# A change to a kernel

A Trainium2 kernel in raw Bass. Each change is traced through the code before it is run; then its result is given, and at the end why.

## The inputs

From the reference program:

~~~python
kernel_name = 'mk_decoder_preln_d1_seqx_r8_b1de40'
~~~

The reference program's inputs, by name, type and shape:

~~~text
x: float32 [4, 256, 256]
ctx_2048: float32 [4, 256, 256]
L0_attn_w_attn: float32 [256, 384]
L0_attn_w_proj: float32 [256, 256]
L0_attn_norm_w: float32 [256]
L0_xattn_q_w: float32 [256, 256]
L0_xattn_q_b: float32 [256]
L0_xattn_k_w: float32 [256, 256]
L0_xattn_k_b: float32 [256]
L0_xattn_v_w: float32 [256, 256]
L0_xattn_v_b: float32 [256]
L0_xattn_k_img_w: float32 [256, 256]
L0_xattn_k_img_b: float32 [256]
L0_xattn_v_img_w: float32 [256, 256]
L0_xattn_v_img_b: float32 [256]
L0_xattn_o_w: float32 [256, 256]
L0_xattn_o_b: float32 [256]
L0_xattn_norm_q_w: float32 [256]
L0_xattn_norm_k_w: float32 [256]
L0_xattn_norm_k_img_w: float32 [256]
L0_ffn_gate_weight: float32 [8, 256]
L0_ffn_gate_up_weights: float32 [8, 352, 256]
L0_ffn_down_weights: float32 [8, 256, 176]
L0_ffn_shared_gate_up: float32 [704, 256]
L0_ffn_shared_down: float32 [256, 352]
~~~

## The kernel

This version passes the check below. Parts that the changes do not touch are left out, as marked.

~~~python
from contextlib import ExitStack
import concourse.bass as bass
from concourse import mybir
ALU = mybir.AluOpType
ACT = mybir.ActivationFunctionType
AX = mybir.AxisListType
F32 = mybir.dt.float32
F32R = mybir.dt.float32r
BF16 = mybir.dt.bfloat16
U32 = mybir.dt.uint32
P = 128
B, S, D = 4, 256, 256
TT = S // P
KC = D // P
NH, HD, NKV = 16, 16, 4
GQ = NH // NKV
QKV = D + 2 * NKV * HD
E, F, FS = 8, 176, 352
FT = E * F + FS
NCH = -(-FT // P)
FLAST = FT - (NCH - 1) * P
NEC = E * F // P
# ... lines 23 to 27 left out
VW = 32
Q_BIAS, K_BIAS, V_BIAS, O_BIAS, Q_NORM, K_NORM, A_NORM = range(7)
class Signal:
    def __init__(self, sem, per):
        self.sem, self.per = sem, per
    def __call__(self, it, k):
        return self.sem, it * self.per + k
class Ring:
    def __init__(self, banks, ready, uses, wrap=True):
        self.banks, self.ready_sem, self.total = banks, ready, len(uses)
        self.place, last = {}, [None] * len(banks)
        for i, (key, reader) in enumerate(uses):
            b = i % len(banks)
            self.place[key] = [i, b, last[b]]
            last[b] = reader
        for key, reader in uses[:len(banks)]:
            if self.place[key][2] is None and wrap:
                self.place[key][2] = last[self.place[key][1]] + (-1,)
    def bank(self, key):
        return self.banks[self.place[key][1]]
    def ready(self, it, key):
        return self.ready_sem, it * self.total + self.place[key][0] + 1
    def wait_free(self, pe, it, key):
        if self.place[key][2] is None:
            return
        signal, k, *before = self.place[key][2]
        if before:
            if isinstance(it, int) and it == 0:
                return
            k -= signal.per
        pe.wait_ge(*signal(it, k))
# ... lines 59 to 78 stand in the diff
assert all(plan.count("F") == NCH + LAG for plan in PLAN.values()) and PLAN["vector"].count("r") == NR
HEAD = ["ln0s", "ln0n", "ctx", "ln0_T", "qkv", "self_split"]
ATTN = [st for st in PLAN["tensor"] if st[-1] not in "F+-"]
CHUNKS = [NCH - 1] + list(range(NEC, NCH - 1)) + list(range(NEC))
def build(nc, a):
# ... lines 84 to 87 left out
    with ExitStack() as ctx:
        def sb(name, shape, dt=F32):
            return ctx.enter_context(nc.sbuf_tensor(name, shape, dt))
        def sem(name):
            return ctx.enter_context(nc.semaphore(name))
# ... lines 93 to 95 left out
        wp = [sb("wp_" + s, [P, KC, D], F32R) for s in "hl"]
        wq = [sb("wq_" + s, [P, KC, D], F32R) for s in "hl"]
        wkv = [sb("wkv_" + s, [P, KC, 2 * D], F32R) for s in "hl"]
        wo = [sb("wo_" + s, [P, KC, D], F32R) for s in "hl"]
        wg = [sb("wg_" + s, [P, KC, GW], F32R) for s in "hl"]
        wu = [sb("wu_" + s, [P, KC, FT], F32R) for s in "hl"]
        wd = [sb("wd_" + s, [P, NCH, D], F32R) for s in "hl"]
        STAGE = 896
        stage = sb("stage", [P, 2, STAGE])
        rows = sb("rows", [P, 7, D])
        rope_c = sb("rope_c", [P, TT, HD])
        rope_s = sb("rope_s", [P, TT, HD])
        ident = sb("ident", [P, P])
# ... lines 109 to 116 left out
        x_in, x1, x2 = (sb(n, [P, TT, D]) for n in ("x_in", "x1", "x2"))
        xn = sb("xn", [P, TT, D])
        xT = [sb("xT_" + s, [P, KC, S], F32R) for s in "hl"]
        fT = [sb("fT_" + s, [P, KC, S], F32R) for s in "hl"]
        ctxT = sb("ctxT", [P, KC, S])
        cT = [sb("cT_" + s, [P, KC, S], F32R) for s in "hl"]
# ... lines 123 to 130 stand in the diff
        QT = sb("QT", [P, NH, S], BF16)
        KT_s = sb("KT_s", [P, NKV, S], BF16)
        KT_x = sb("KT_x", [P, NH, S], BF16)
        V_s = sb("V_s", [P, TT, NKV, VW])
        V_x = sb("V_x", [P, TT, NH, VW])
        mx = sb("mx", [P, NH, 3])
        nmx, nmr = sb("nmx", [P, TT, NH]), sb("nmr", [P, TT, NH])
# ... lines 138 to 144 stand in the diff
        cpT = stage[0:3 * E, 0, 2 * S:2 * S + P].bitcast(BF16)
        flat = stage[:].rearrange("p a n -> p (a n)")
        cb = flat[:, 3 * S:7 * S].rearrange("p (n s) -> p n s", n=2)
        act_p = [sb("act_" + s, [P, 2, S], F32R) for s in "hl"]
        gt = sb("gt", [P, 6, TT, E])
# ... lines 150 to 152 left out
        bank = [ctx.enter_context(nc.psum_tensor(f"bank{i}", [P, 512], F32)) for i in range(8)]
# ... lines 154 to 159 left out
        ln_stats, ln_mv, ln_ve, ln_rstd, xn_ready, xh_ready, xl_ready = (
            [sig(f"ln{k}_{n}", 1) for k in range(3)] for n in ("stats", "mv", "ve", "rstd", "xn_ready", "high_ready", "low_ready"))
        rope_parts, rot_ready, v_self, v_ctx = sig("rope_parts", TT), sig("rot_ready", TT), sig("v_self", TT), sig("v_ctx", TT)
        high_ready, rest_ready, middle_ready, low_ready = ({w: sig(f"{w}_{n}_ready", TT) for w in ("q", "k", "ck", "xq")}
                                                           for n in ("high", "rest", "middle", "low"))
        QT_ready, KTs_ready, KTx_ready = sig("QT_ready", 8), sig("KTs_ready", 1), sig("KTx_ready", 4)
        RMS = ["ctx_kv", "self_proj", "xq"]
# ... lines 167 to 169 left out
        exp_ready, oT_ready = sig("exp_ready", 2 * NH), sig("oT_ready", 8)
        rden_ready, y_ready, yh_ready, yl_ready = sig("rden_ready", 4), sig("y_ready", 4), sig("yh_ready", 2), sig("yl_ready", 2)
        res_ready, x1_ready, x2_ready = sig("res_ready", 2), sig("x1_ready", 1), sig("x2_ready", 1)
        tanh_ready, fa_ready, fb_ready = (sig(n, NCH) for n in ("tanh_ready", "fa_ready", "fb_ready"))
        fc_ready, cb_ready = sig("fc_ready", NEC), sig("cb_ready", (NEC + 1) // 2)
        ah_ready, al_ready, down_done = (sig(n, NCH) for n in ("ah_ready", "al_ready", "down_done"))
        lgT_ready, gate_step, gate_exp = sig("lgT_ready", 1), sig("gate_step", 14), sig("gate_exp", 1)
        cp_ready, cpT_ready, x3_ready, out_done = sig("cp_ready", 1), sig("cpT_ready", 1), sig("x3_ready", 1), sig("out_done", 16)
        g_readers = {"ln1_T": [(xl_ready[1], 1)], "ctx_kv": [(v_ctx, t + 1) for t in range(TT)],
# ... lines 179 to 186 stand in the diff
                for g in range(4):
                    g_readers[f"{name}{kind}{g}"] = [(signal, k * NH + 4 * g + j + 1) for j in range(4)]
        G = T = Ring(bank[0:4], sem("g_ready"), [((st, i), r) for st in ATTN for i, r in enumerate(g_readers.get(st, ()))])
        O = Ring([bank[4]], sem("pv_ready"),
# ... lines 191 to 197 stand in the diff
            if n == 1:
                f_uses.append((("router", 1), (gate_step, 2)))
            if n == 3:
                f_uses.append((("router", 2), (cpT_ready, 1)))
            if c < NEC and c % 2 == 0:
                f_uses.append((("cb", c // 2), (cb_ready, c // 2 + 1)))
        FR = Ring([bank[5], bank[6]], sem("f_ready"), f_uses, wrap=False)
        pieces = [(by_row_chunk("w_attn"), wqkv[0][:], wqkv[1][:]),
                  (by_row_chunk("k_img_w"), wkv[0][:, :, 0:D], wkv[1][:, :, 0:D]),
                  (by_row_chunk("v_img_w"), wkv[0][:, :, D:], wkv[1][:, :, D:]),
# ... lines 208 to 214 left out
                    pieces.append((a[name][c * P:(c + 1) * P, s0:s1].unsqueeze(1), w[0][:, c:c + 1, s0:s1], w[1][:, c:c + 1, s0:s1]))
        for c0 in range(0, NCH - 1, 3):
            c1 = min(c0 + 3, NCH - 1)
            pieces.append((a["wd"][c0 * P:c1 * P, :].rearrange("(c p) n -> p c n", p=P), wd[0][:, c0:c1], wd[1][:, c0:c1]))
# ... lines 219 to 225 stand in the diff
        def staged(n):
            rows_, c, w = pieces[n][1].shape
            assert c * w <= STAGE
            return stage[0:rows_, n % 2, 0:c * w].rearrange("p (c n) -> p c n", c=c)
# ... lines 230 to 232 left out
        CUT = {"q": (lambda t: heads(rot[:, t, 0:NH * HD]), stack, NH, QPOS),
               "k": (lambda t: heads(rot[:, t, NH * HD:]), stack_k, NKV, KPOS),
               "ck": (lambda t: heads(kn[:, t]), stack, NH, KPOS),
               "xq": (lambda t: heads(res[:, t]), stack, NH, QPOS)}
        def blocks(which, t):
            return CUT[which][1][:, t].rearrange("p h (r c) -> p h r c", c=HD)
        def cut_rest(e, engine, which, it):
            src, _, nh, (hpos, mpos, lpos) = CUT[which]
            for t in range(TT):
                e.wait_ge(*high_ready[which](it, t + 1))
                engine.tensor_tensor(src(t), src(t), blocks(which, t)[:, :, hpos][:, :, 0], ALU.subtract).then_inc(rest_ready[which].sem, 1)
            for t in range(TT):
                e.wait_ge(*middle_ready[which](it, t + 1))
                engine.tensor_tensor(blocks(which, t)[:, :, lpos], src(t), blocks(which, t)[:, :, mpos][:, :, 0], ALU.subtract)\
                    .then_inc(low_ready[which].sem, 1)
        def two(ap):
            return ap.rearrange("p (c n) -> p c n", c=2)
        def first(it):
            return isinstance(it, int) and it == 0
        def run(plan, it, steps, ffn_steps, attn=True, ffn=True, head=True, after=None):
            for i, st in enumerate(plan):
                name = st.rstrip("0123456789+-")
                if name == "F":
                    if ffn and ffn_steps:
                        ffn_steps(it - 1, plan[:i].count("F"))
# ... lines 258 to 273 left out
        def program(e, plan, steps, ffn_steps, after=None):
# ... lines 275 to 284 left out
        block = ctx.enter_context(nc.Block())
        @block.sync
        def _(sp):
# ... lines 288 to 293 left out
            for dst, name in ((ident, "ident"), (rope_c, "rope_c"), (rope_s, "rope_s"), (identb, "identb")):
# ... lines 295 to 310 left out
        def _(e):
            A = nc.scalar
            def weight(n):
                e.wait_ge(w_loaded[n % 2], 16 * (n // 2 + 1))
                A.copy(pieces[n][1], staged(n)).then_inc(wh_ready, 1)
            def context_high(it):
                e.wait_ge(*ctx_loaded(it, 16))
                A.copy(cT[0][:], ctxT[:]).then_inc(ch_ready.sem, 1)
            def x_load(it):
                e.wait_ge(*x1_ready(it - 1, 1))
                e.dma_start(x_in[:], x_v[it]).then_inc(x_loaded.sem, 16)
            def ctx_load(it):
# ... lines 323 to 325 left out
            def ln(k):
                ring = (H, G, R)[k]
                def step(it):
                    e.wait_ge(*ring.ready(it, (f"ln{k}_T", 0)))
                    dst = fT[0] if k == 2 else xT[0]
                    A.copy(dst[:], two(ring.bank((f"ln{k}_T", 0))[:])).then_inc(xh_ready[k].sem, 1)
                return step
            def cut(which, it, source_ready):
                src, _, nh, (hpos, mpos, _) = CUT[which]
                e.wait_ge(*source_ready)
                for t in range(TT):
                    A.copy(blocks(which, t)[:, :, hpos], src(t).unsqueeze(2).to_broadcast([P, nh, 3, HD])).then_inc(high_ready[which].sem, 1)
                for t in range(TT):
                    e.wait_ge(*rest_ready[which](it, t + 1))
# ... lines 340 to 350 stand in the diff
            def sumsq(st, src, ready):
                r = RMS.index(st)
                def step(it):
                    e.wait_ge(*ready(it))
                    for t in range(TT):
                        ins = A.activation(rot2[:, t, 0:D // 2].bitcast(BF16), src(t), ACT.Square, scale=D ** -0.5, accum_out=ssq[:, r, t:t + 1])
                    ins.then_inc(ssq_ready.sem, 1)
                return step
            def exps(kind, width):
                st = kind + "_attn"
                def step(it, g):
                    for j in range(4):
                        key = (f"{st}{g}", j)
                        n = 4 * g + j + (NH if kind == "x" else 0)
                        e.wait_ge(*T.ready(it, key))
                        groups = max((n - PSLOTS) // 4 + 1, 0)
                        e.wait_ge(O.ready_sem, it * O.total + groups)
                        A.activation(prob[:, n % PSLOTS, 0:width], T.bank(key)[:, 0:width], ACT.Exp, scale=HD ** -0.5)\
                            .then_inc(exp_ready.sem, 1)
                return step
            def place_maxima(k):
                def step(it):
                    e.wait_ge(*nmT_ready(it, k + 1))
                    for r in range(3):
# ... lines 375 to 384 stand in the diff
                     "ctx_split": ctx_split, "x_split": x_split,
                     "ctx_kv": sumsq("ctx_kv", lambda t: kn[:, t], lambda it: raw_ready(it, 1)),
                     "xq": sumsq("xq", lambda t: res[:, t], lambda it: raw_ready(it, 2)),
                     "self_proj": sumsq("self_proj", lambda t: G.bank(pb)[:, t * D:(t + 1) * D], lambda it: G.ready(it, pb)),
                     "self_nm": place_maxima(0), "x_nm": place_maxima(1), "self_attn": exps("self", S + P), "x_attn": exps("x", 2 * S), "self_y": y_high("self"), "x_y": y_high("x")}
            def ffn(it, n):
                if n < NCH:
                    r = P if CHUNKS[n] < NCH - 1 else FLAST
                    e.wait_ge(*FR.ready(it, ("gu", n)))
# ... lines 394 to 402 stand in the diff
                    if j >= 2:
                        e.wait_ge(*fc_ready(it, 2 * (j - 1)))
                    w = 2 * S if CHUNKS[n] + 1 < NEC else S
                    A.copy(cb[:, j % 2, 0:w], FR.bank(("cb", j))[:, 0:w]).then_inc(cb_ready.sem, 1)
                if 1 <= n <= NCH:
                    m = n - 1
                    c = CHUNKS[m]
                    r = P if c < NCH - 1 else FLAST
                    e.wait_ge(*(fc_ready(it, c + 1) if c < NEC else fb_ready(it, m + 1)))
# ... lines 412 to 417 stand in the diff
        def _(e):
            L = nc.gpsimd
            def weight(n):
                e.wait_ge(wh_ready, n + 1)
                L.tensor_tensor(pieces[n][2], staged(n), pieces[n][1], ALU.subtract).then_inc(wl_ready, 1)
            def context_low(it):
                e.wait_ge(*ch_ready(it, 1))
                L.tensor_tensor(cT[1][:], ctxT[:], cT[0][:], ALU.subtract).then_inc(cl_ready.sem, 1)
            def ln(k):
                def step(it):
                    e.wait_ge(*ln_mv[k](it, 1))
                    L.tensor_tensor(ve[:], mv[:, :, 1], eps[:, 0], ALU.add).then_inc(ln_ve[k].sem, 1)
                    e.wait_ge(*ln_ve[k](it, 1))
                    L.tensor_tensor(rstd[:], ve[:], neghalf[:], ALU.pow).then_inc(ln_rstd[k].sem, 1)
                return step
            def rms(st):
                r = RMS.index(st)
                def step(it):
                    e.wait_ge(*ssq_ready(it, r + 1))
                    L.tensor_tensor(ms[:, r], ssq[:, r], eps[:, 1], ALU.add).then_inc(ms_ready.sem, 1)
                    e.wait_ge(*ms_ready(it, r + 1))
# ... lines 439 to 445 stand in the diff
                    r = P if CHUNKS[m] < NCH - 1 else FLAST
                    e.wait_ge(*ah_ready(it, m + 1))
                    L.tensor_tensor(act_p[1][0:r, m % 2], act[0:r, m % 2], act_p[0][0:r, m % 2], ALU.subtract).then_inc(al_ready.sem, 1)
            L.memset(eps[:, 0], LN_EPS)
            L.memset(eps[:, 1], RMS_EPS)
            L.memset(neghalf[:], -0.5).then_inc(pool_const, 1)
# ... lines 452 to 455 left out
        def _(e):
# ... lines 457 to 475 left out
            def ln(k):
                src = (x_in, x1, x2)[k]
                def step(it):
                    e.wait_ge(*ln_rstd[k](it, 1))
                    for t in range(TT):
                        ins = V.tensor_scalar(xn[:, t], src[:, t], mv[:, t, 0:1], rstd[:, t:t + 1], ALU.subtract, ALU.mult)
                    ins.then_inc(xn_ready[k].sem, 1)
                return step
            def ln_low(k):
                ring = (H, G, R)[k]
                def step(it):
                    key = (f"ln{k}_T", 0)
                    e.wait_ge(*xh_ready[k](it, 1))
                    hl = fT if k == 2 else xT
                    V.tensor_tensor(hl[1][:], two(ring.bank(key)[:]), hl[0][:], ALU.subtract).then_inc(xl_ready[k].sem, 1)
                return step
            def qkv(it):
                pair = lambda ap, n: ap.rearrange("p (h c j) -> p h c j", c=HD // 2, j=2)
                n = NH + NKV
                for t in range(TT):
                    key = ("qkv", t)
                    e.wait_ge(*H.ready(it, key))
                    ps = H.bank(key)
                    qk = pair(ps[:, 0:n * HD], n)
                    cs = rope_c[:, t].rearrange("p (c j) -> p c j", j=2)
                    sn = rope_s[:, t].rearrange("p (c j) -> p c j", j=2)
                    V.tensor_tensor(heads(rot[:, t]), heads(ps[:, 0:n * HD]), rope_c[:, t].unsqueeze(1).to_broadcast([P, n, HD]), ALU.mult)
# ... lines 503 to 506 left out
                    V.tensor_copy(V_s[:, t, :, 0:HD], heads(ps[:, n * HD:QKV])).then_inc(v_self.sem, 1)
                    e.wait_ge(*rope_parts(it, t + 1))
                    V.tensor_tensor(rot[:, t], rot[:, t], rot2[:, t], ALU.add).then_inc(rot_ready.sem, 1)
            def ctx_kv(it):
                for t in range(TT):
                    key = ("ctx_kv", t)
                    e.wait_ge(*G.ready(it, key))
                    ps = G.bank(key)
                    ins = V.tensor_tensor(kn[:, t], ps[:, 0:D], rows[:, K_BIAS], ALU.add)
                    if t == TT - 1:
                        ins.then_inc(raw_ready.sem, 1)
                    V.tensor_tensor(V_x[:, t, :, 0:HD], heads(ps[:, D:]), heads(rows[:, V_BIAS]), ALU.add).then_inc(v_ctx.sem, 1)
            def norm(st, buf, row):
                r = RMS.index(st)
                def step(it):
                    e.wait_ge(*rms_ready(it, r + 1))
                    for t in range(TT):
                        ins = V.scalar_tensor_tensor(buf[:, t], buf[:, t], rrms[:, r, t:t + 1], rows[:, row], ALU.mult, ALU.mult)
                    ins.then_inc(normed.sem, 1)
                return step
            def evacuate(st, count, dst, ready):
                def step(it):
                    for i in range(count):
                        e.wait_ge(*G.ready(it, (st, i)))
                        out, signal = dst(i)
                        V.tensor_copy(out, G.bank((st, i))[0:SW, :].bitcast(BF16).rearrange("p (h s) -> p h s", s=S)).then_inc(signal.sem, 1)
                return step
            def row_max(kind):
                st = kind + "_max"
                def step(it, h):
                    key = (f"{st}{h // 4}", h % 4)
                    e.wait_ge(*T.ready(it, key))
                    ps = T.bank(key)
                    if kind == "self":
                        ins = V.tensor_reduce(mx[:, h], ps[:, 0:3 * P].rearrange("p (b k) -> p b k", k=P), AX.X, ALU.max)
                    else:
                        ins = V.tensor_reduce(mx[:, h, 0:TT], two(ps[:]), AX.X, ALU.max)
# ... lines 544 to 546 left out
                    k = 0 if kind == "self" else 1
                    e.wait_ge(*head_max(it, (k + 1) * NH))
                    if kind == "self":
# ... lines 550 to 556 left out
                    V.scalar_tensor_tensor(nmr[:], nmx[:], -1.0, nmp[:, :, 0], ALU.mult, ALU.subtract).then_inc(nm_step.sem, 1)
# ... lines 558 to 560 left out
                    V.tensor_tensor(nmp[:, :, 2], nmr[:], nmp[:, :, 1], ALU.subtract).then_inc(nmp_ready.sem, 1)
                return step
            def nm_out(kind):
                def step(it):
                    key = (kind + "_nm", 0)
                    e.wait_ge(*G.ready(it, key))
                    V.tensor_copy(nmT[:], G.bank(key)[0:3 * NH, 0:S]).then_inc(nmT_ready.sem, 1)
                return step
            def attn(kind):
                st = kind + "_attn"
                def step(it, after):
                    for g in ((), (0,), (1,), (2, 3))[after]:
                        e.wait_ge(*O.ready(it, (st, g)))
# ... lines 574 to 596 stand in the diff
                r = RMS.index("self_proj")
                e.wait_ge(*rms_ready(it, r + 1))
                for t in range(TT):
                    ins = V.scalar_tensor_tensor(res[:, t], G.bank(key)[:, t * D:(t + 1) * D], rrms[:, r, t:t + 1], rows[:, A_NORM],
                                                 ALU.mult, ALU.mult)
                ins.then_inc(res_ready.sem, 1)
                e.wait_ge(*res_ready(it, 1))
                V.tensor_tensor(x1[:], res[:], x_in[:], ALU.add).then_inc(x1_ready.sem, 1)
            def xq(it):
                key = ("xq", 0)
                e.wait_ge(*G.ready(it, key))
                V.tensor_tensor(res[:], two(G.bank(key)[:]), rows[:, Q_BIAS].unsqueeze(1).to_broadcast([P, TT, D]), ALU.add)\
                    .then_inc(raw_ready.sem, 1)
            def stored(it):
                carry(*out_done(it, 16))
            def x_proj(it):
                key = ("x_proj", 0)
                e.wait_ge(*R.ready(it, key))
                V.tensor_tensor(res[:], two(R.bank(key)[:]), rows[:, O_BIAS].unsqueeze(1).to_broadcast([P, TT, D]), ALU.add)\
                    .then_inc(res_ready.sem, 1)
                e.wait_ge(*res_ready(it, 2))
                V.tensor_tensor(x2[:], res[:], x1[:], ALU.add).then_inc(x2_ready.sem, 1)
# ... lines 619 to 625 stand in the diff
                     "x_T": evacuate("x_T", 4, lambda i: (QT[0:SW, 4 * i:4 * i + 4], QT_ready), None),
                     "self_max": row_max("self"), "x_max": row_max("x"), "self_attn": attn("self"), "x_attn": attn("x"),
                     "self_o": out_tokens("self"), "x_o": out_tokens("x"), "self_proj": self_proj, "xq": xq, "x_proj": x_proj, "stored": stored}
            def router(it, k):
                lg = FR.bank(("router", 1))[:, 0:TT * E].rearrange("p (t e) -> p t e", e=E)
                wide = lambda ap: ap.unsqueeze(2).to_broadcast([P, TT, E])
                if k == 0:
                    e.wait_ge(*FR.ready(it, ("router", 1)))
                elif k in (5, 6):
                    carry(*gate_step(it, k))
                else:
                    e.wait_ge(*gate_step(it, k))
                if k == 0:
                    ins = V.tensor_reduce(gm[:, 0], lg, AX.X, ALU.max)
                elif k == 1:
                    ins = V.tensor_tensor(gt[:, 0], lg, wide(gm[:, 0]), ALU.subtract)
                elif k == 2:
                    e.wait_ge(*gate_exp(it, 1))
                    ins = V.tensor_reduce(gm[:, 1], gt[:, 1], AX.X, ALU.add)
                elif k == 3:
                    ins = V.reciprocal(gm[:, 2], gm[:, 1])
                elif k == 4:
                    ins = V.tensor_tensor(gt[:, 2], gt[:, 1], wide(gm[:, 2]), ALU.mult)
                elif k == 5:
                    for t in range(TT):
                        ins = V.max(top[:, t], gt[:, 2, t])
                elif k == 6:
                    for t in range(TT):
                        ins = V.max_index(topi[:, t], top[:, t], gt[:, 2, t])
                elif k == 7:
                    ins = V.tensor_copy(topf[:], topi[:])
                elif k == 8:
                    for j in range(2):
                        ins = V.tensor_tensor(gt[:, 3 + j], iota_e[:].unsqueeze(1).to_broadcast([P, TT, E]),
                                              topf[:, :, j:j + 1].to_broadcast([P, TT, E]), ALU.is_equal)
                elif k == 9:
                    ins = V.tensor_tensor(gt[:, 3], gt[:, 3], gt[:, 4], ALU.add)
                elif k == 10:
                    ins = V.tensor_tensor(gt[:, 5], gt[:, 3], gt[:, 2], ALU.mult)
                elif k == 11:
                    ins = V.tensor_copy(cp[:, :, 0], gt[:, 5])
                elif k == 12:
                    ins = V.tensor_tensor(gt[:, 4], gt[:, 5], cp[:, :, 0], ALU.subtract)
                elif k == 13:
                    ins = V.tensor_copy(cp[:, :, 1], gt[:, 4])
                else:
                    ins = V.tensor_tensor(cp[:, :, 2], gt[:, 4], cp[:, :, 1], ALU.subtract)
                ins.then_inc(gate_step.sem if k < NR - 1 else cp_ready.sem, 1)
            steps["router"] = router
            def ffn(it, n):
                if n < NCH:
                    c = CHUNKS[n]
                    r = P if c < NCH - 1 else FLAST
                    ps = FR.bank(("gu", n))
                    slot = act[0:r, n % 2]
                    if n == 0:
                        e.wait_ge(*FR.ready(it, ("gu", 0)))
                        V.tensor_copy(lgT[FLAST:FLAST + E, :], ps[FLAST:FLAST + E, 0:S]).then_inc(lgT_ready.sem, 1)
                    e.wait_ge(*tanh_ready(it, n + 1))
                    V.scalar_tensor_tensor(slot, slot, 1.0, ps[0:r, 0:S], ALU.add, ALU.mult).then_inc(fa_ready.sem, 1)
                    e.wait_ge(*fa_ready(it, n + 1))
                    V.scalar_tensor_tensor(slot, slot, 0.5, ps[0:r, S:2 * S], ALU.mult, ALU.mult).then_inc(fb_ready.sem, 1)
                    if n == 3:
                        e.wait_ge(*FR.ready(it, ("router", 2)))
# ... lines 690 to 694 left out
                if n == NCH + LAG - 1:
                    e.wait_ge(*down_done(it, NCH))
                    V.tensor_tensor(x2[:], two(Y[:]), x2[:], ALU.add).then_inc(x3_ready.sem, 1)
# ... lines 698 to 708 left out
        def _(e):
# ... lines 710 to 715 left out
            def tile(t):
                return slice(t * P, (t + 1) * P)
# ... lines 718 to 720 left out
            def values_bank_free(it):
                if not first(it):
                    e.wait_ge(*oT_ready(it - 1, 4))
            def ln(k):
                ring = (H, G, R)[k]
                def step(it):
# ... lines 727 to 732 left out
                    ring.wait_free(e, it, key)
# ... lines 734 to 736 left out
                    ins.then_inc(ring.ready_sem, 1)
                return step
            def qkv(it):
                weights(it, 1)
                e.wait_ge(*xh_ready[0](it, 1))
                e.wait_ge(*xl_ready[0](it, 1))
                for t in range(TT):
                    key = ("qkv", t)
                    H.wait_free(e, it, key)
                    product(H.bank(key)[:, 0:QKV], xT, tile(t), wqkv, slice(0, QKV), range(KC)).then_inc(H.ready_sem, 1)
            def ctx_kv(it):
# ... lines 748 to 750 left out
                for t in range(TT):
                    key = ("ctx_kv", t)
                    G.wait_free(e, it, key)
                    product(G.bank(key)[:], cT, tile(t), wkv, slice(0, 2 * D), range(KC)).then_inc(G.ready_sem, 1)
            def unstack(st, cuts):
                def step(it):
                    i = 0
                    for which in cuts:
                        _, stk, nh, _ = CUT[which]
                        e.wait_ge(*low_ready[which](it, TT))
                        for h0 in range(0, nh, 4):
                            key = (st, i)
                            G.wait_free(e, it, key)
                            ps = G.bank(key)[0:SW, :].bitcast(BF16).rearrange("p (h s) -> p h s", s=S)
                            for h in range(4):
                                for t in range(TT):
                                    ins = e.transpose(ps[:, h, tile(t)], stk[:, t, h0 + h, :], identb[:])
                            ins.then_inc(G.ready_sem, 1)
                            i += 1
                return step
            def self_max(it, g):
# ... lines 772 to 774 left out
                for h in range(4 * g, 4 * g + 4):
                    key = (f"self_max{g}", h % 4)
                    ps = T.bank(key)
                    T.wait_free(e, it, key)
                    e.matmul(ps[:, 0:3 * P].rearrange("p (b k) -> p b k", k=P)[:, 0:3:2], identb[:], mask_q[:].unsqueeze(1).to_broadcast([P, 2, P]),
                             start=True, stop=False, skip_group_check=True)
                    e.matmul(ps[:, 0:P], QT[0:SW, h, 0:P], KT_s[0:SW, h // GQ, 0:P], start=False, stop=False, skip_group_check=True)
                    e.matmul(ps[:, P:3 * P], QT[0:SW, h, P:S], KT_s[0:SW, h // GQ, :], start=False, stop=True, skip_group_check=True)\
                        .then_inc(T.ready_sem, 1)
            def x_max(it, g):
                e.wait_ge(*QT_ready(it, 4 + g + 1))
                e.wait_ge(*KTx_ready(it, g + 1))
                for h in range(4 * g, 4 * g + 4):
# ... lines 788 to 792 left out
                    ins.then_inc(T.ready_sem, 1)
            def attn(kind):
                st = kind + "_attn"
                k = 0 if kind == "self" else 1
                def values(it, g):
                    if kind == "self" and g == 0 and not first(it):
                        e.wait_ge(*xl_ready[2](it - 1, 1))
                    if kind == "x" and g == 0 and not (isinstance(it, int) and it == B - 1):
# ... lines 801 to 803 left out
                    for kt in range(TT):
                        for j in range(4):
# ... lines 806 to 808 left out
                            v = V_s[:, kt, h // GQ, :] if kind == "self" else V_x[:, kt, h, :]
                            p = prob[:, (k * NH + h) % PSLOTS, :]
                            if kind == "self" and kt == 1:
                                o, p = out[VW * j:VW * (j + 1), P:S], p[:, S:S + P]
                            else:
                                o, p = out[VW * j:VW * (j + 1), 0:S], p[:, kt * S:(kt + 1) * S]
                            ins = e.matmul(o, v, p, start=kt == 0, stop=kt == TT - 1, skip_group_check=True, tile_position=(0, VW * j))
                    ins.then_inc(O.ready_sem, 1)
                def maxima(it):
                    key = (kind + "_nm", 0)
                    e.wait_ge(*nmp_ready(it, k + 1))
                    G.wait_free(e, it, key)
                    ps = G.bank(key)[0:3 * NH, 0:S]
                    for t in range(TT):
                        ins = e.matmul(ps[:, tile(t)], nmp[:, t].rearrange("p r h -> p (r h)"), identb[:], start=True, stop=True,
                                       skip_group_check=True)
                    ins.then_inc(G.ready_sem, 1)
                def step(it, group):
# ... lines 827 to 829 left out
                    for h in range(4 * group, 4 * group + 4):
                        key = (f"{st}{group}", h % 4)
                        ps = T.bank(key)
                        T.wait_free(e, it, key)
                        if kind == "self":
                            kT = KT_s[:, h // GQ]
                            e.matmul(ps[:, 0:3 * P].rearrange("p (b k) -> p b k", k=P)[:, 0:3:2], identb[:], mask_k[:].unsqueeze(1).to_broadcast([P, 2, P]),
                                     start=True, stop=False, skip_group_check=True)
                            e.matmul(ps[:, 0:S], kT[:, 0:P], QT[:, h, :], start=False, stop=False, skip_group_check=True)
                            ins = e.matmul(ps[:, S:S + P], kT[:, P:S], QT[:, h, P:S], start=False, stop=True, skip_group_check=True)
                        else:
                            kT = KT_x[:, h]
                            e.matmul(ps[:, 0:S], kT[:, 0:P], QT[:, h, :], start=True, stop=True, skip_group_check=True)
                            ins = e.matmul(ps[:, S:2 * S], kT[:, P:S], QT[:, h, :], start=True, stop=True, skip_group_check=True)
                        ins.then_inc(T.ready_sem, 1)
                        if h % 4 == 1 and h > 4:
                            values(it, h // 4 - 1)
                    if group == 3:
# ... lines 848 to 880 stand in the diff
                    ring.wait_free(e, it, (st, 0))
                    for t in range(TT):
                        ins = product(two(ring.bank((st, 0))[:])[:, t], lhs, tile(t), rhs, slice(0, D), range(KC))
                    ins.then_inc(ring.ready_sem, 1)
                return step
            (self_nm, self_attn), (x_nm, x_attn) = attn("self"), attn("x")
            steps = {"ln0_T": ln(0), "ln1_T": ln(1), "ln2_T": ln(2), "qkv": qkv, "ctx_kv": ctx_kv, "self_T": unstack("self_T", ("k", "q")), "ctx_T": unstack("ctx_T", ("ck",)), "x_T": unstack("x_T", ("xq",)),
                     "self_max": self_max, "x_max": x_max, "self_nm": self_nm, "x_nm": x_nm,
                     "self_attn": self_attn, "x_attn": x_attn, "self_o": to_tokens("self"), "x_o": to_tokens("x"),
                     "self_y": y_transposed("self"), "x_y": y_transposed("x"),
                     "self_proj": project("self_proj", xT, wp, 4, [(yh_ready, 1), (yl_ready, 1)]),
                     "xq": project("xq", xT, wq, 5, [(xh_ready[1], 1), (xl_ready[1], 1)]),
                     "x_proj": project("x_proj", xT, wo, 6, [(yh_ready, 2), (yl_ready, 2)])}
            def ffn(it, n):
                if n == 0:
                    e.wait_ge(wl_ready, NPIECE)
                    e.wait_ge(*xh_ready[2](it, 1))
                    e.wait_ge(*xl_ready[2](it, 1))
                if n < NCH:
# ... lines 900 to 904 left out
                    ps = FR.bank(key)
                    product(ps[0:FLAST + E if last else P, 0:S], wg, gc, fT, slice(0, S), range(KC))
                    product(ps[0:FLAST if last else P, S:2 * S], wu, uc, fT, slice(0, S), range(KC)).then_inc(FR.ready_sem, 1)
                if n == 1:
                    e.wait_ge(*lgT_ready(it, 1))
                    FR.wait_free(e, it, ("router", 1))
                    for t in range(TT):
                        ins = e.matmul(FR.bank(("router", 1))[:, t * E:(t + 1) * E], lgT[FLAST:FLAST + E, tile(t)],
                                       ident[FLAST:FLAST + E, FLAST:FLAST + E], start=True, stop=True, skip_group_check=True)
                    ins.then_inc(FR.ready_sem, 1)
                if n == 3:
# ... lines 916 to 919 left out
                    ins.then_inc(FR.ready_sem, 1)
                if n < NCH and CHUNKS[n] < NEC and CHUNKS[n] % 2 == 0:
# ... lines 922 to 927 left out
                    ins.then_inc(FR.ready_sem, 1)
                if n >= LAG:
# ... lines 930 to 934 left out
                    for t in range(TT):
                        for i, (ai, wi) in enumerate(((0, 0), (0, 1), (1, 0))):
                            ins = e.matmul(two(Y[:])[:, t], act_p[ai][0:r, m % 2, tile(t)], wd[wi][0:r, c, :],
# ... lines 938 to 941 left out
_OUT = ((B, S, D), "float32")
def _constants(np):
# ... lines 944 to 950 left out
    for e in range(E):
        sel_exp[:, e, e * F:(e + 1) * F] = 1.0
    return {"rope_c": by_tile(np.repeat(cos, 2, axis=1)), "rope_s": by_tile(np.stack([-sin, sin], axis=-1).reshape(S, HD)),
            "ident": np.eye(P, dtype=np.float32), "identb": np.eye(P, dtype=np.float32),
# ... lines 955 to 959 left out
def kernel(**inputs):
# ... lines 961 to 966 left out
    lay = {
# ... lines 968 to 971 left out
        "wg": _np.concatenate([gu[:, :F].reshape(E * F, D), sgu[:FS], g["L0_ffn_gate_weight"]]).T,
        "wu": _np.concatenate([gu[:, F:].reshape(E * F, D), sgu[FS:]]).T,
        "wd": _np.concatenate([g["L0_ffn_down_weights"].transpose(0, 2, 1).reshape(E * F, D), g["L0_ffn_shared_down"].T]),
        "rows": _np.stack([g["L0_xattn_" + n] for n in ("q_b", "k_img_b", "v_img_b", "o_b", "norm_q_w", "norm_k_img_w")]
# ... lines 976 to 979 left out
    for name, v in lay.items():
        v = _np.array(v, dtype=_ml_dtypes.bfloat16) if name in _BF16 else _np.ascontiguousarray(v)
        arrays["in_" + name] = v
        aps[name] = nc.dram_tensor("in_" + name, v.shape, mybir.dt.from_np(v.dtype), kind="ExternalInput").ap()
# ... lines 984 to 987 left out
~~~

## The check

Each version is built for the chip and then run in the instruction-level simulator with its race detector on. The run must end, and the outputs must be finite and agree with the reference within bounds. A version can fail by a data race, a semaphore race, a deadlock, NaN or inf, wrong values, a read of memory that it has not written, or a refusal by the build. The simulator fills memory that was never written with NaN and refuses most reads of bytes that still belong to an earlier tile.

## Change 1, to the kernel above

~~~diff
--- before.py
+++ after.py
@@ -59,20 +59,20 @@
 LAG = 2
 PLAN = {
     "tensor": """
-        self_T x_proj- self_max0 ln2_T- self_max1 F self_max2 F self_max3 F self_nm ctx_kv
-        self_attn0 self_attn1 self_attn2 self_attn3 F self_o F self_y self_proj F F ln1_T ctx_T xq F ln0_T+ F x_T
-        x_max0 qkv+ x_max1 F x_max2 x_max3 F x_nm F F x_attn0 x_attn1 F x_attn2 F x_attn3 F x_o x_y""",
+        self_T x_o- ctx_kv self_max0 x_y- self_max1 x_proj- self_max2 self_max3 ln2_T- self_nm F ctx_T F
+        self_attn0 self_attn1 self_attn2 self_attn3 self_o F self_y F self_proj F F ln1_T F xq F ln0_T+ F x_T
+        x_max0 qkv+ x_max1 F x_max2 F x_max3 F x_nm F F x_attn0 x_attn1 F x_attn2 F x_attn3""",
     "vector": """
-        self_T x_proj- ln2s- self_max0 self_max1 ln2n- self_max2 self_max3 ln2_T- self_max4 self_max5 self_max6 self_max7
-        F self_max8 self_max9 self_max10 self_max11 F self_max12 self_max13 self_max14 self_max15 r self_nm F r ctx_kv
-        r r self_attn0 r r r self_attn1 r r r self_attn2 r r r r r self_attn3 F self_o F self_y ctx_split self_proj
-        ln1s F F ln1n ln1_T ctx_T ln0s+ xq F ln0n+ x_split ln0_T+ F x_T
-        x_max0 x_max1 x_max2 x_max3 qkv+ x_max4 x_max5 x_max6 x_max7 F x_max8 x_max9 x_max10 x_max11
-        x_max12 x_max13 x_max14 x_max15 F x_nm F F x_attn0 x_attn1 F x_attn2 F x_attn3 F x_o self_split+ x_y stored-""",
+        self_T x_o- ctx_kv self_max0 self_max1 self_max2 self_max3 ctx_split x_y- self_max4 self_max5 self_max6 self_max7
+        x_proj- ln2s- self_max8 self_max9 self_max10 self_max11 self_max12 ln2n- self_max13 self_max14 self_max15 ln2_T-
+        self_nm F ctx_T F r r r r self_attn0 r r r self_attn1 r r r self_attn2 r r r r r self_attn3 self_o F self_y F
+        self_proj ln1s F ln1n F ln1_T ln0s+ F xq F ln0n+ x_split ln0_T+ F x_T
+        x_max0 x_max1 x_max2 x_max3 qkv+ x_max4 x_max5 x_max6 x_max7 F x_max8 x_max9 x_max10 x_max11 F
+        x_max12 x_max13 x_max14 x_max15 F x_nm F F x_attn0 x_attn1 F x_attn2 F x_attn3 stored-""",
     "scalar": """
-        ctx_load+ ln2s- ln2_T- F F self_nm F ctx_kv ctx+ self_attn0 self_attn1 self_attn2 self_attn3 F self_y F self_proj
-        ln1s F ctx_split F ln1_T x_load+ ln0s+ xq F x_split ln0_T+ F F F x_nm F F x_attn0 x_attn1 F x_attn2 F x_attn3 F
-        self_split+ x_y"""}
+        ctx_load+ ctx_kv x_y- ctx_split ln2s- ln2_T- self_nm F F ctx+ self_attn0 self_attn1 self_attn2 self_attn3
+        F self_y F self_proj ln1s F F ln1_T x_load+ ln0s+ F xq F x_split ln0_T+ F self_split+ F F F x_nm F F
+        x_attn0 x_attn1 F x_attn2 F x_attn3"""}
 PLAN = {engine: plan.split() for engine, plan in PLAN.items()}
 PLAN["gpsimd"] = PLAN["scalar"]
 NR = 15
@@ -123,8 +123,8 @@
         bn, mv = sb("bn", [P, TT, 6]), sb("mv", [P, TT, 2])
         ve, rstd = sb("ve", [P, TT]), sb("rstd", [P, TT])
         rot, rot2 = (sb(n, [P, TT, (NH + NKV) * HD]) for n in ("rot", "rot2"))
-        res = sb("res", [P, TT, D])
-        kn = sb("kn", [P, TT, D])
+        kn_res = sb("kn_res", [P, 2 * TT, D])
+        kn, res, oT = kn_res[:, 0:TT], kn_res[:, TT:], kn_res[:].rearrange("p a n -> p (a n)").rearrange("p (g s) -> p g s", g=4)
         ssq, ms, rrms = sb("ssq", [P, 3, TT]), sb("ms", [P, 3, TT]), sb("rrms", [P, 3, TT])
         stack = sb("stack", [P, TT, NH, SW], BF16)
         stack_k = sb("stack_k", [P, TT, NKV, SW], BF16)
@@ -138,7 +138,6 @@
         nmp = sb("nmp", [P, TT, 3, NH], BF16)
         nmT = sb("nmT", [3 * NH, S], BF16)
         prob = sb("prob", [P, PSLOTS, 2 * S])
-        oT = stack[:].rearrange("p t h c -> p (t h c)")[:, 0:8 * S].bitcast(F32).rearrange("p (g s) -> p g s", g=4)
         rden = sb("rden", [P, TT, NH])
         act = stage[:, 0, 0:2 * S].rearrange("p (n s) -> p n s", n=2)
         lgT = stage[:, 0, 2 * S:3 * S]
@@ -179,8 +178,7 @@
                      "self_T": [(KTs_ready, 1)] + [(QT_ready, i + 1) for i in range(4)],
                      "ctx_T": [(KTx_ready, i + 1) for i in range(4)], "x_T": [(QT_ready, i + 5) for i in range(4)],
                      "self_nm": [(nmT_ready, 1)], "x_nm": [(nmT_ready, 2)],
-                     "self_o": [(y_ready, 1), (y_ready, 2)], "x_o": [(y_ready, 3), (y_ready, 4)],
-                     "self_y": [(yl_ready, 1)], "x_y": [(yl_ready, 2)],
+                     "self_o": [(y_ready, 1), (y_ready, 2)], "self_y": [(yl_ready, 1)],
                      "self_proj": [(res_ready, 1)], "xq": [(raw_ready, 2)]}
         for kind, signal in (("_max", head_max), ("_attn", exp_ready)):
             for k, name in enumerate(("self", "x")):
@@ -191,7 +189,7 @@
                  [((st, g), (oT_ready, 4 * k + g + 1)) for k, st in enumerate(("self_attn", "x_attn")) for g in range(4)])
         H = Ring([bank[4]], sem("head_ready"), [(("ln0_T", 0), (xl_ready[0], 1)), (("qkv", 0), (v_self, 1)), (("qkv", 1), (v_self, 2))],
                  wrap=False)
-        R = Ring([bank[4]], sem("tail_ready"), [(("x_proj", 0), (res_ready, 2)), (("ln2_T", 0), (xl_ready[2], 1))], wrap=False)
+        R = Ring([bank[4]], sem("tail_ready"), [(("x_o", 0), (y_ready, 3)), (("x_o", 1), (y_ready, 4)), (("x_y", 0), (yl_ready, 2)), (("x_proj", 0), (res_ready, 2)), (("ln2_T", 0), (xl_ready[2], 1))], wrap=False)
         f_uses = []
         for n, c in enumerate(CHUNKS):
             f_uses.append((("gu", n), (fb_ready, n + 1)))
@@ -219,7 +217,7 @@
         pieces.append((a["wd"][(NCH - 1) * P:FT, :].unsqueeze(1), wd[0][0:FLAST, NCH - 1:NCH], wd[1][0:FLAST, NCH - 1:NCH]))
         NPIECE = len(pieces)
         W_AFTER = {"ln0_T": range(1, 3), "self_split": range(3, NSMALL)}
-        late = ["ctx_kv", "self_attn3", "self_y", "self_proj", "ctx_split", "x_split", "x_nm", "x_attn3", "x_y"]
+        late = ["ctx_split", "self_nm", "self_attn3", "self_y", "self_proj", "ln1_T", "x_split", "x_nm", "x_attn3"]
         per = -(-(NPIECE - NSMALL) // len(late))
         for i, st in enumerate(late):
             W_AFTER[st] = range(min(NSMALL + i * per, NPIECE), min(NSMALL + (i + 1) * per, NPIECE))
@@ -340,11 +338,11 @@
                     A.copy(blocks(which, t)[:, :, mpos], src(t).unsqueeze(2).to_broadcast([P, nh, 2, HD])).then_inc(middle_ready[which].sem, 1)
             def self_split(it):
                 if not first(it):
-                    e.wait_ge(*G.ready(it - 1, ("x_o", 1)))
+                    e.wait_ge(*G.ready(it - 1, ("x_T", 3)))
                 cut("q", it, rot_ready(it, TT))
                 cut("k", it, rot_ready(it, TT))
             def ctx_split(it):
-                e.wait_ge(*G.ready(it, ("self_o", 1)))
+                e.wait_ge(*G.ready(it, ("self_T", 4)))
                 cut("ck", it, normed(it, 1))
             def x_split(it):
                 cut("xq", it, normed(it, 2))
@@ -375,10 +373,11 @@
                         e.dma_start(QT[SW + r:SW + r + 1], nmT[r * NH:(r + 1) * NH]).then_inc(nm_placed.sem, 16)
                 return step
             def y_high(kind):
+                ring = R if kind == "x" else G
                 def step(it):
                     key = (kind + "_y", 0)
-                    e.wait_ge(*G.ready(it, key))
-                    A.copy(xT[0][:], two(G.bank(key)[:])).then_inc(yh_ready.sem, 1)
+                    e.wait_ge(*ring.ready(it, key))
+                    A.copy(xT[0][:], two(ring.bank(key)[:])).then_inc(yh_ready.sem, 1)
                 return step
             pb = ("self_proj", 0)
             steps = {"x_load": x_load, "ctx_load": ctx_load, "ctx": context_high, "ln0_T": ln(0), "ln1_T": ln(1), "ln2_T": ln(2), "self_split": self_split,
@@ -394,9 +393,6 @@
                     if n >= 2:
                         e.wait_ge(*al_ready(it, n - 1))
                     A.activation(act[0:r, n % 2], FR.bank(("gu", n))[0:r, 0:S], ACT.Tanh, scale=0.5).then_inc(tanh_ready.sem, 1)
-                if n == 2:
-                    e.wait_ge(*gate_step(it, 2))
-                    A.activation(gt[:, 1], gt[:, 0], ACT.Exp).then_inc(gate_exp.sem, 1)
                 if n < NCH and CHUNKS[n] < NEC and CHUNKS[n] % 2 == 0:
                     j = CHUNKS[n] // 2
                     e.wait_ge(*FR.ready(it, ("cb", j)))
@@ -412,6 +408,9 @@
                     if m >= 2:
                         e.wait_ge(*down_done(it, m - 1))
                     A.copy(act_p[0][0:r, m % 2], act[0:r, m % 2]).then_inc(ah_ready.sem, 1)
+                if n == 1:
+                    e.wait_ge(*gate_step(it, 2))
+                    A.activation(gt[:, 1], gt[:, 0], ACT.Exp).then_inc(gate_exp.sem, 1)
             weight(0)
             program(e, PLAN["scalar"], steps, ffn, lambda st: [weight(n) for n in W_AFTER.get(st, ())])
         @block.gpsimd
@@ -439,7 +438,7 @@
                     L.tensor_tensor(rrms[:, r], ms[:, r], neghalf[:], ALU.pow).then_inc(rms_ready.sem, 1)
                 return step
             steps = {"ctx": context_low, "ln0s": ln(0), "ln1s": ln(1), "ln2s": ln(2),
-                     "self_split": lambda it: cut_rest(e, L, "k", it), "ctx_split": lambda it: cut_rest(e, L, "ck", it), "ctx_kv": rms("ctx_kv"), "self_proj": rms("self_proj"), "xq": rms("xq")}
+                     "self_split": lambda it: (cut_rest(e, L, "q", it), cut_rest(e, L, "k", it)), "ctx_split": lambda it: cut_rest(e, L, "ck", it), "ctx_kv": rms("ctx_kv"), "self_proj": rms("self_proj"), "xq": rms("xq")}
             def ffn(it, n):
                 if 1 <= n <= NCH:
                     m = n - 1
@@ -574,23 +573,25 @@
                         V.tensor_copy(oT[:, g], O.bank((st, g))[:, 0:S]).then_inc(oT_ready.sem, 1)
                 return step
             def out_tokens(kind):
+                ring = R if kind == "x" else G
                 k = 0 if kind == "self" else 1
                 def step(it):
                     for t in range(TT):
                         key = (kind + "_o", t)
-                        e.wait_ge(*G.ready(it, key))
-                        ps = G.bank(key)[:].rearrange("p (h c) -> p h c", c=VW)
+                        e.wait_ge(*ring.ready(it, key))
+                        ps = ring.bank(key)[:].rearrange("p (h c) -> p h c", c=VW)
                         V.reciprocal(rden[:, t], ps[:, :, HD]).then_inc(rden_ready.sem, 1)
                         e.wait_ge(*rden_ready(it, k * TT + t + 1))
                         V.tensor_tensor(heads(xn[:, t]), ps[:, :, 0:HD], rden[:, t].unsqueeze(2).to_broadcast([P, NH, HD]), ALU.mult)\
                             .then_inc(y_ready.sem, 1)
                 return step
             def y_low(kind):
+                ring = R if kind == "x" else G
                 k = 0 if kind == "self" else 1
                 def step(it):
                     key = (kind + "_y", 0)
                     e.wait_ge(*yh_ready(it, k + 1))
-                    V.tensor_tensor(xT[1][:], two(G.bank(key)[:]), xT[0][:], ALU.subtract).then_inc(yl_ready.sem, 1)
+                    V.tensor_tensor(xT[1][:], two(ring.bank(key)[:]), xT[0][:], ALU.subtract).then_inc(yl_ready.sem, 1)
                 return step
             def self_proj(it):
                 key = ("self_proj", 0)
@@ -619,7 +620,7 @@
             steps = {"ln0s": ln_stats_of(0), "ln1s": ln_stats_of(1), "ln2s": ln_stats_of(2), "ln0n": ln(0), "ln1n": ln(1), "ln2n": ln(2),
                      "ln0_T": ln_low(0), "ln1_T": ln_low(1), "ln2_T": ln_low(2),
                      "self_nm": nm_out("self"), "x_nm": nm_out("x"), "self_y": y_low("self"), "x_y": y_low("x"),
-                     "qkv": qkv, "ctx_kv": ctx_kv, "ctx_split": norm("ctx_kv", kn, K_NORM), "self_split": lambda it: cut_rest(e, V, "q", it),
+                     "qkv": qkv, "ctx_kv": ctx_kv, "ctx_split": norm("ctx_kv", kn, K_NORM),
                      "x_split": lambda it: (norm("xq", res, Q_NORM)(it), cut_rest(e, V, "xq", it)),
                      "self_T": evacuate("self_T", 5, lambda i: (QT[0:SW, 4 * i - 4:4 * i], QT_ready) if i else (KT_s[0:SW], KTs_ready), None),
                      "ctx_T": evacuate("ctx_T", 4, lambda i: (KT_x[0:SW, 4 * i:4 * i + 4], KTx_ready), None),
@@ -848,33 +849,34 @@
                         values(it, 3)
                 return maxima, step
             def to_tokens(kind):
+                ring = R if kind == "x" else G
                 k = 0 if kind == "self" else 1
                 def step(it):
                     e.wait_ge(*oT_ready(it, 4 * (k + 1)))
                     for t in range(TT):
                         key = (kind + "_o", t)
-                        G.wait_free(e, it, key)
+                        ring.wait_free(e, it, key)
                         for g in range(4):
-                            ins = e.transpose(G.bank(key)[:, g * P:(g + 1) * P], oT[:, g, tile(t)], ident[:])
-                        ins.then_inc(G.ready_sem, 1)
+                            ins = e.transpose(ring.bank(key)[:, g * P:(g + 1) * P], oT[:, g, tile(t)], ident[:])
+                        ins.then_inc(ring.ready_sem, 1)
                 return step
             def y_transposed(kind):
+                ring = R if kind == "x" else G
                 k = 0 if kind == "self" else 1
                 def step(it):
                     key = (kind + "_y", 0)
-                    G.wait_free(e, it, key)
+                    ring.wait_free(e, it, key)
                     e.wait_ge(*y_ready(it, (k + 1) * TT))
                     for c in range(KC):
                         for t in range(TT):
-                            ins = e.transpose(two(G.bank(key)[:])[:, c, tile(t)], xn[:, t, c * P:(c + 1) * P], ident[:])
-                    ins.then_inc(G.ready_sem, 1)
+                            ins = e.transpose(two(ring.bank(key)[:])[:, c, tile(t)], xn[:, t, c * P:(c + 1) * P], ident[:])
+                    ins.then_inc(ring.ready_sem, 1)
                 return step
             def project(st, lhs, rhs, n, waits):
                 ring = R if st == "x_proj" else G
                 def step(it):
                     if st == "x_proj":
                         e.wait_ge(wl_ready, n)
-                        e.wait_ge(*oT_ready(it, 8))
                     weights(it, n)
                     for w, k in waits:
                         e.wait_ge(*w(it, k))
~~~

### Trace

1. The hunks, in order.
- PLAN: x_o and x_y become `x_o-` and `x_y-`, run one iteration later; ctx_kv, ctx_T, ctx_split, self_split+, F and r move.
- `kn_res` replaces kn and res; oT moves from `stack` onto it; the old oT line goes.
- g_readers loses x_o and x_y; R on bank 4 gains three uses.
- `late` names other scalar steps.
- self_split and ctx_split wait on other G uses.
- y_high, out_tokens, y_low, to_tokens and y_transposed choose R or G by `kind`.
- The gate Exp moves from n == 2 to the end of n == 1.
- The q cut goes from vector to gpsimd.
- x_proj loses `oT_ready(it, 8)`.

2. Build counts. NCH = ceil(1760/128) = 14, so each plan needs 16 F. Tensor has 2 + 7 + 7 = 16. Vector has 4 + 5 + 2 + 5 = 16. Scalar has 2 + 11 + 3 = 16, where line 2 holds F3 to F13 less the two of x_nm: F3, F4, F5, F6, F7, F8, F9, then F10 to F12, F13, F14, and line 3 holds the rest. The split in that sentence is miscounted: line 1 has 2, line 2 has 12, line 3 has 2, which is again 16. Vector r is 4 + 3 + 3 + 5 = 15 = NR.

3. The overlay. kn_res holds 4 * 256 floats per partition; oT[:, 0:2] is kn and oT[:, 2:4] is res. Size equals the two removed tensors. Can self_attn overwrite a live kn? Scalar high and middle reads precede gpsimd rest and low through `rest_ready` and `middle_ready`. PE ctx_T does `e.wait_ge(*low_ready[which](it, TT))`, and vector's ctx_T evacuation, which waits on G, stands before self_attn0. Every kn access is finished before oT[:, 0] is written.

4. Can self_proj write res while PE still reads oT? Vector self_o waits for `ring.ready(it, (self_o, 1))`, issued on the last transpose, and self_proj follows. For the cross part, res holds xq until x_T; the transposes wait low_ready xq and vector evacuates x_T before x_attn1. Then oT is read by `x_o-`; vector waits for both uses there, and only afterwards runs ctx_kv (kn) and `x_proj-` (res). Closed in both directions.

5. The stack buffer carries q, ck and xq in turn. ctx_split waits G.ready(self_T, 4): self_T has key 0 for k and 1 to 4 for q, so q is fully read. x_split waits normed 2, which vector issues after evacuating ctx_T. self_split+ for it + 1 waits G.ready(it, (x_T, 3)), the last xq read. The old wait on x_o protected the oT alias, which is gone.

6. The q cut on gpsimd. Scalar order is q high, q middle, k high, k middle; gpsimd order is q rest, q low, k rest, k low. They interlock without a cycle. Operands are rot and stack, both SBUF, as gpsimd requires. Who holds back the next rot write? PE self_T waits low_ready for q and k, and vector evacuates self_T before the next qkv+. Vector's missing self_split entry resembles "ctx" in HEAD, which vector also lacks; the run body is left out.

7. Bank 4. R order is x_o 0, x_o 1, x_y, x_proj, ln2_T, with readers y_ready 3, y_ready 4, yl_ready 2, res_ready 2, xl_ready 1. PE plan issues them in that order. The first has no wait_free, but to_tokens waits `oT_ready(it, 4 * (k + 1))` = 8, so every O group has been evacuated. That also covers the wait dropped from x_proj. self values g 0 waits xl_ready[2](it - 1). H uses were evacuated before x values by the unseen lines 801 to 803, which are untouched. Scalar and vector reads of x_y are separated by yh_ready.

8. The G ring. Indices are self_T 0 to 4, ctx_kv 5 and 6, self_max 7 to 22, self_nm 23, ctx_T 24 to 27, self_attn from 28. ctx_kv 0 takes bank 1 and waits QT_ready 1; self_max0 takes banks 3, 0, 1, 2 and waits QT_ready 3, 4 and v_ctx 1, 2. ctx_T's last takes bank 3 and waits nmT_ready 1. self_attn's first waits KTx_ready 1. Each reader precedes the need on vector.

9. Is there a cycle early in an iteration? Vector runs self_T, x_o-, ctx_kv, four maxima, ctx_split, x_y-. ctx_split needs scalar ctx_kv (raw_ready 1) and gpsimd rms; both come first there. Scalar x_y- needs PE x_y, after self_max0 and x_o, both fed by vector's earlier steps. Vector x_y- then needs only yh_ready. PE x_proj- stands after self_max1 and vector x_proj- after self_max7, while self_max2 needs only maxima 5 to 8. gpsimd reaches ln2s- after ctx_split, whose norm vector has already issued. No cycle.

10. The Exp move. Scalar n = 1 first does tanh and the act copy for m = 0, then waits gate_step 2. Vector runs F0, ctx_T, F1, r, r; F1 needs tanh 2, already issued. r 0 needs router 1, which PE issues at n = 1 after lgT_ready and fb_ready 1. r 2 waits gate_exp, released by this Exp. cp is ready by r 14 before self_attn3, ahead of PE's n = 3. For n = 3, cb 0 on bank 5 waits fb_ready 4, which vector gives after self_y. Closed.

11. Shared xn and xT. x_o- writes xn after ln0_T+ was consumed on vector (xh_ready[0]). ln2n- writes xn after vector x_y-, whose yh_ready follows the transposes. xT is overwritten by scalar x_y- after R.ready, and PE matmuls complete in program order as the Trainium skill's TensorE page states, so qkv+ has read it. V_x and KT_x writes follow G uses issued after the previous x_attn. cT is rewritten at ctx+, after scalar ctx_kv waited raw_ready from vector.

12. Middle of an iteration. Scalar self_split+ waits rot_ready, given at vector qkv+, after F9 and x_max3; scalar has already issued its F9. rot2 as sumsq scratch is next written in ctx_kv, after scalar waited rot_ready. All `late` names occur unsuffixed in the scalar plan, so weights finish in iteration 0; PE F0 waits NPIECE.

13. Forecast: no fault follows from the printed lines. The riskiest new access is the oT write over kn and res; ctx_T and x_T evacuations before the attention steps, and the x_o- wait before ctx_kv, close it. The remaining doubt lies in the left-out run and program bodies.

Verdict before the run: it passes the check (chance of passing: 83 in 100).

### Result

The version passed the check.

## Why change 1 passed

A near version deadlocked:

~~~text
DeadlockException: Deadlock detected!
simulate(): machine quiescent with 7 timeline(s) still parked — deadlock:
  Core 0: ACT waits for PE, PE waits for DVE, DVE waits for ACT.
  The program has branches, so an instruction said to be still to come may never run.
  Core 0: ACT is stuck at I-464 (RegisterAlu, just before kernel.py:366): g_ready (Sem189) is 125 and must be >= 126. PE I-3466 (Matmult, kernel.py:768) adds 1 on each pass of its loop, and PE is stuck in that loop at I-3840; 173 more instructions would add to it.
[cut]
~~~

From that version to this one:

~~~diff
--- before.py
+++ after.py
@@ -394,7 +394,4 @@
                         e.wait_ge(*al_ready(it, n - 1))
                     A.activation(act[0:r, n % 2], FR.bank(("gu", n))[0:r, 0:S], ACT.Tanh, scale=0.5).then_inc(tanh_ready.sem, 1)
-                if n == 2:
-                    e.wait_ge(*gate_step(it, 2))
-                    A.activation(gt[:, 1], gt[:, 0], ACT.Exp).then_inc(gate_exp.sem, 1)
                 if n < NCH and CHUNKS[n] < NEC and CHUNKS[n] % 2 == 0:
                     j = CHUNKS[n] // 2
@@ -412,4 +409,7 @@
                         e.wait_ge(*down_done(it, m - 1))
                     A.copy(act_p[0][0:r, m % 2], act[0:r, m % 2]).then_inc(ah_ready.sem, 1)
+                if n == 1:
+                    e.wait_ge(*gate_step(it, 2))
+                    A.activation(gt[:, 1], gt[:, 0], ACT.Exp).then_inc(gate_exp.sem, 1)
             weight(0)
             program(e, PLAN["scalar"], steps, ffn, lambda st: [weight(n) for n in W_AFTER.get(st, ())])
~~~

The place most easily broken is the router softmax on scalar. Vector now runs `F ctx_T F r r r r self_attn0`. Its third `r` waits `gate_exp`, so the Exp must issue before scalar blocks in the self_attn exps. Scalar's plan has `self_nm F F ctx+ self_attn0`: only n = 0 and n = 1 come first. `if n == 1:` at the end of scalar's ffn puts the Exp there. Its `gate_step` 2 comes from vector's first two `r`, which need nothing later from scalar.

The near version left it under `if n == 2:`, and scalar reaches that F only after self_attn3. ACT waits for g_ready 126. G has 87 uses per iteration and self_attn starts at index 28, so 126 = 87 + 39 is index 38, head 10 in iteration 1. PE stops after head 9, likely in `values` for group 1, which shares bank 4 with group 0. Vector evacuates that in self_attn1, behind the third `r`. That closes ACT, PE, DVE, ACT; the PE and DVE waits are inferred, since the part of the message shown names only ACT's semaphore.

In the earlier kernel scalar's third F (n = 2) stood before self_attn0. The rule, that every signal must issue before its engine blocks on something depending on it, comes from the code.

On a chip. No chip run of this version is shown, and a pass in the simulator leaves that open.

The trace in hindsight. Step 10 decided it: it follows the Exp to n = 1 and to the `gate_exp` wait. It does not test the n = 2 alternative.

Step 2 is false at "2 + 11 + 3": the scalar lines hold 2, 12 and 2, as it then corrects. Step 12 is false at "after F9 and x_max3" and "its F9": nine F precede vector's qkv+ and scalar's self_split+, so the last is F8. The conclusion stands. Step 3 is loose about its signals: the high copy precedes the rest cut through `high_ready`, and `rest_ready` puts scalar's middle copy after that cut. Its conclusion stands too.

Step 6 leaned on the left-out run body, step 7 on the unseen lines inside `values`. The result settles both doubts for the simulator, and step 13's doubt about run and program.

To carry over. When a plan change moves steps between engines' fixed orders, find each signal that an n-indexed side branch gives, and check that its n still comes before the engine blocks on work that needs that signal.
